# A change to a kernel

A Trainium2 kernel in Tile for eight cores. Each change is traced through the code before it is run; then its result is given, and at the end why.

## The inputs

From the reference program:

~~~python
kernel_name = 'mk_seq_preln_d1_jaxref_r8_ee266e'
~~~

The reference program's inputs, by name, type and shape, before any split over the cores:

~~~text
L0_attn_x: bfloat16 [16, 256, 256]
L0_attn_w_q_down: bfloat16 [192, 256]
L0_attn_q_norm_w: bfloat16 [192]
L0_attn_w_q_nope: bfloat16 [2048, 192]
L0_attn_w_q_rope: bfloat16 [1024, 192]
L0_attn_w_kv_down: bfloat16 [64, 256]
L0_attn_kv_norm_w: bfloat16 [64]
L0_attn_w_k_nope: bfloat16 [2048, 64]
L0_attn_w_v_up: bfloat16 [2048, 64]
L0_attn_w_k_rope: bfloat16 [64, 256]
L0_attn_w_o: bfloat16 [256, 2048]
L0_ffn_up_kernel: bfloat16 [256, 1024]
L0_ffn_up_bias: bfloat16 [1024]
L0_ffn_down_kernel: bfloat16 [1024, 256]
L0_ffn_down_bias: bfloat16 [256]
~~~

## The kernel

This version passes the check below. Lines that stand in the diff are not repeated here, as marked.

~~~python
from contextlib import ExitStack
import numpy as np
import ml_dtypes
import concourse.bass as bass
import concourse.tile as tile
from concourse import mybir
from concourse.kernels.custom_comms.mesh import tile_mesh_allgather_device
ALL = ("core_a", "core_b", "hbm")
GROUPS = [list(range(8))]
F32 = mybir.dt.float32
BF = mybir.dt.bfloat16
I32 = mybir.dt.int32
U16 = mybir.dt.uint16
AF = mybir.ActivationFunctionType
OP = mybir.AluOpType
AX = mybir.AxisListType
SHIFT = 55.0
SCALE = 192.0 ** -0.5
def input_shard_spec():
    return {
        "L0_attn_x": (ALL, None, None),
        "L0_attn_w_v_up": (ALL, None),
        "L0_attn_w_o": (None, ALL),
        "L0_ffn_up_kernel": (None, ALL),
        "L0_ffn_down_kernel": (ALL, None),
    }
def _tables():
    inv = 1.0 / 10000.0 ** (np.arange(0, 64, 2, dtype=np.float32) / 64.0)
    fr = np.arange(256, dtype=np.float32)[:, None] * inv[None, :]
    cos, sin = np.cos(fr), np.sin(fr)
    q = np.stack([np.tile(cos.T, (4, 1)), np.tile(sin.T, (4, 1))], axis=1)
    k = np.stack([cos.reshape(2, 128, 32), sin.reshape(2, 128, 32)], axis=0)
    k = k.transpose(2, 1, 0, 3)
    k = np.ascontiguousarray(k).astype(np.float32).reshape(128, 128)
    first = np.concatenate([np.eye(128).astype(ml_dtypes.bfloat16).view(np.float32), k], axis=1)
    return np.ascontiguousarray(first), q.astype(ml_dtypes.bfloat16)
def kernel(tc, ins, outs):
    nc = tc.nc
    out = outs[0]
    x = ins["L0_attn_x"]
    cst_np, qtab_np = _tables()
    cst_d = nc.inline_tensor(cst_np, name="cst")
    qtab_d = nc.inline_tensor(qtab_np, name="qtab")
    with (
        tc.sbuf_pool(name="const", bufs=1) as cp,
# ... lines 46 to 59 stand in the diff
            return pools["o"].tile(shape, dt, name=name, tag="o")
        pools = {}
        cst = C([128, 192], F32, "cst")
        ident = cst[:, 0:64].bitcast(BF)
        ktab = cst[:, 64:192].rearrange("p (t c d) -> p t c d", t=2, c=2)
        x_sb = C([128, 4, 256], BF, "x_sb")
        natq = C([96, 2, 256], BF, "natq")
        natk = C([128, 256], BF, "natk")
        wqp = C([128, 3104], BF, "wq")
        wq = wqp[:, 0:3072].rearrange("p (h e q) -> p h e q", h=8, e=2)
        wk_ = C([128, 8, 2, 64], BF, "wk_")
        wr = C([128, 8, 192], BF, "wr")
        qtab = C([128, 2, 256], BF, "qtab_sb")
        nw = C([128, 256], BF, "nw")
        upb = C([8, 128], BF, "upb")
        upw = C([128, 2, 128], BF, "upw")
        dnw = C([128, 256], BF, "dnw")
        wv = C([128, 2, 64], BF, "wv")
        wo = C([128, 2, 256], BF, "wo")
        dbias = C([128, 256], BF, "dbias")
        def row(name, n):
            return ins[name][:].rearrange("(a b) -> a b", a=1).broadcast_to([128, n])
        xr = x[:, :, :].rearrange("b (s p) h -> p (b s) h", p=128)
        nc.sync.dma_start(out=x_sb[:, 0:2, :], in_=xr[:, 0:2, :])
        nc.scalar.dma_start(out=cst[:], in_=cst_d[:, :])
        nc.sync.dma_start(out=natq[:], in_=ins["L0_attn_w_q_down"][:, :].rearrange("(a p) h -> p a h", p=96))
        nc.sync.dma_start(out=natk[0:64, :], in_=ins["L0_attn_w_kv_down"][:, :])
        nc.sync.dma_start(out=natk[64:128, :], in_=ins["L0_attn_w_k_rope"][:, :])
        nc.sync.dma_start(out=wr[:], in_=ins["L0_attn_w_q_rope"][:, :].rearrange("(r j) q -> r j q", j=8))
        nc.sync.dma_start(out=x_sb[:, 2:4, :], in_=xr[:, 2:4, :])
        nc.sync.dma_start(out=wq, in_=ins["L0_attn_w_q_nope"][:, :].rearrange("(h p e) q -> p h e q", p=128, e=2))
        nc.sync.dma_start(out=wk_[:], in_=ins["L0_attn_w_k_nope"][:, :].rearrange("(h p e) q -> p h e q", p=128, e=2))
        nc.gpsimd.dma_start(out=nw[:, 0:192], in_=row("L0_attn_q_norm_w", 192))
        nc.gpsimd.dma_start(out=nw[:, 192:256], in_=row("L0_attn_kv_norm_w", 64))
        nc.gpsimd.dma_start(out=dnw[:], in_=ins["L0_ffn_down_kernel"][:, :])
        nc.gpsimd.dma_start(out=upw[:], in_=ins["L0_ffn_up_kernel"][:, :].rearrange("(k p) f -> p k f", p=128))
        nc.sync.dma_start(out=qtab[:], in_=qtab_d[:, :, :])
        nc.sync.dma_start(out=wo[:], in_=ins["L0_attn_w_o"][:, :].rearrange("(k p) v -> p k v", p=128))
        nc.sync.dma_start(out=wv[:], in_=ins["L0_attn_w_v_up"][:, :].rearrange("(h v) l -> v h l", v=128))
        nc.sync.dma_start(out=upb[:], in_=ins["L0_ffn_up_bias"][:].rearrange("(a b) -> a b", a=8))
        nc.sync.dma_start(out=dbias[:], in_=row("L0_ffn_down_bias", 256))
        nshift = C([128, 1], F32, "nshift")
        eps5 = C([128, 1], F32, "eps5")
        eps6 = C([128, 1], F32, "eps6")
        nhalf = C([128, 4], F32, "nhalf")
        kt_tok = C([128, 4, 129], BF, "kt_tok")
        st = C([128, 4, 6], F32, "st")
        mv = C([128, 4, 2], F32, "mv")
        rs1 = C([128, 4], F32, "rs1")
        xn = C([128, 4, 256], BF, "xn")
        xnT = C([128, 2, 512], BF, "xnT")
        cqT = C([96, 2, 512], BF, "cqT")
        Kp = C([128, 512], BF, "Kp")
        ss = C([128, 4, 2], F32, "ss")
        rr = C([128, 4, 2], F32, "rr")
        wT = C([128, 2, 320], BF, "wT")
        junk = C([128, 256], BF, "junk")
        R = C([96, 2, 2, 16, 4, 8], BF, "R")
        M = C([96, 2, 1024], BF, "M")
        vcol = C([128, 8], F32, "vcol")
        pack = C([128, 768], BF, "pack")
        pall = C([128, 8, 768], BF, "pall")
        Qps, abs_, t1s, t3s = [], [], [], []
        for b in range(2):
            Qps.append(C([128, 4, 4, 256], BF, f"Qp{b}"))
            abs_.append(C([128, 2, 4, 256], BF, f"ab{b}"))
            t1s.append(C([128, 4, 256], BF, f"t1{b}"))
            t3s.append(C([128, 4, 256], BF, f"t3{b}"))
        def rsqrt_cols(dst, src, n, eps):
            nc.gpsimd.tensor_scalar(dst, src, eps, None, op0=OP.add)
            nc.gpsimd.tensor_tensor(dst, dst, nhalf[:, 0:n], op=OP.pow)
        def rsqrt_act(dst, src, n, eps):
# ... lines 132 to 139 stand in the diff
            rsqrt_act(rs1[:, 2 * b:2 * b + 2], mv[:, 2 * b:2 * b + 2, 1], 2, 1e-5)
            for t in (2 * b, 2 * b + 1):
# ... lines 142 to 167 stand in the diff
                    nc.tensor.matmul(prs[i], lhsT=xnT[:, kk, t * 128:t * 128 + 128], rhs=wT[:, kk, 0:256], start=(kk == 0), stop=(kk == 1))
            for i in range(2):
                t = 2 * b + i
                for kk in range(2):
                    nc.tensor.matmul(pk[:, i, :], lhsT=xnT[:, kk, t * 128:t * 128 + 128], rhs=wT[:, kk, 256:320], start=(kk == 0), stop=(kk == 1))
            return prs, pk
        def proj_norm(b, prs):
            for i in range(2):
                t = 2 * b + i
                nc.scalar.activation(junk[:, 0:192], prs[i][:, 0:192], AF.Square, scale=192.0 ** -0.5, accum_out=ss[:, t, 0:1])
                nc.scalar.activation(junk[:, 192:256], prs[i][:, 192:256], AF.Square, scale=0.125, accum_out=ss[:, t, 1:2])
            s2 = ss[:, 2 * b:2 * b + 2, :].rearrange("p t c -> p (t c)")
            r2 = rr[:, 2 * b:2 * b + 2, :].rearrange("p t c -> p (t c)")
            rsqrt_act(r2, s2, 4, 1e-6)
        def rope_k(b, pk):
            m1 = wk.tile([128, 2, 2, 32], F32, name="m1")
            m2 = wk.tile([128, 2, 2, 32], F32, name="m2")
            for i in range(2):
                prk = pk[:, i, :].rearrange("p (a d) -> p a d", a=2)
                cosb = ktab[:, i, 0:1, :].broadcast_to([128, 2, 32])
                sinb = ktab[:, i, 1:2, :].broadcast_to([128, 2, 32])
                nc.vector.tensor_tensor(m1[:, i], prk, cosb, op=OP.mult)
                nc.vector.tensor_tensor(m2[:, i], prk, sinb, op=OP.mult)
# ... lines 191 to 223 stand in the diff
                        ps = slice(64 * h2, 64 * h2 + 64)
                        o = J * 384 + e * 192 + c * 96
                        nc.tensor.matmul(pa[h2][:, J * 64:J * 64 + 64], lhsT=wqp[ps, o:o + 128], rhs=wk_[ps, J, e, :], start=(e == 0), stop=(e == 1))
            Mv = M[:, c, :].rearrange("p (j h l) -> p j h l", j=8, h=2)
            for h2 in range(2):
                nc.scalar.copy(Mv[:, :, h2, :], pa[h2][0:96, :].rearrange("p (j l) -> p j l", j=8))
        def rope_mm(b, g, dst):
            bs = slice(b * 256, b * 256 + 256)
            for a in range(2):
# ... lines 233 to 238 stand in the diff
            A, B = abs_[b][:, 0, gs, :], abs_[b][:, 1, gs, :]
            t1, t3 = t1s[b], t3s[b]
            cosb = qtab[:, 0:1, :].broadcast_to([128, 2, 256])
            sinb = qtab[:, 1:2, :].broadcast_to([128, 2, 256])
            t2 = wk.tile([128, 2, 256], BF, name="t2")
            t4 = wk.tile([128, 2, 256], BF, name="t4")
            Q = Qps[b]
            nc.vector.tensor_tensor(t1[:, gs], A, cosb, op=OP.mult)
            nc.vector.tensor_tensor(t2[:], B, sinb, op=OP.mult)
            if b == 0:
                def strips(a, ta, tb, op):
                    for h4 in range(4):
                        ps = slice(32 * h4, 32 * h4 + 32)
                        eng = nc.gpsimd if h4 == 3 else nc.vector
                        eng.tensor_tensor(Q[32 * a:32 * a + 32, h4, gs, :], ta[ps, gs], tb[ps], op=op)
                strips(0, t1, t2, OP.subtract)
                nc.vector.tensor_tensor(t3[:, gs], B, cosb, op=OP.mult)
# ... lines 256 to 280 stand in the diff
        hi = C([128, 512], BF, "hi")
        lo = C([128, 512], BF, "lo")
        lo2 = C([128, 512], BF, "lo2")
        g4 = C([128, 16, 32], BF, "g4")
        g5 = C([128, 4, 128], BF, "g5")
        sclb = C([128, 16], BF, "sclb")
        iscb = C([128, 16], BF, "iscb")
# ... lines 288 to 294 stand in the diff
                nc.tensor.transpose(pq[:, kk, :], upw[:, kk, :], ident)
            nc.vector.tensor_copy(wt_[:].rearrange("p a b -> p (a b)"), pq[:].rearrange("p a b -> p (a b)"))
        def quant_b():
            nc.vector.tensor_scalar(wa[:].rearrange("p a b -> p (a b)").bitcast(U16), wtf, 0x7FFF, None, op0=OP.bitwise_and)
            amax = C([128, 16], F32, "amax")
            nc.vector.tensor_reduce(amax[:], wa[:], axis=AX.X, op=OP.max)
# ... lines 301 to 312 stand in the diff
            nc.vector.tensor_scalar(lo[:], qf, 0.25, 0.5, op0=OP.is_ge, op1=OP.mult)
            nc.vector.tensor_scalar(lo2[:], qf, 0.75, 0.5, op0=OP.is_ge, op1=OP.mult)
            nc.vector.tensor_scalar(hi[:], qf, 1.0, None, op0=OP.max)
            nc.vector.tensor_scalar(hi[:].bitcast(U16), hi[:].bitcast(U16), 0x20, None, op0=OP.add)
            nc.vector.tensor_scalar(hi[:].bitcast(U16), hi[:].bitcast(U16), 0xFFC0, None, op0=OP.bitwise_and)
            nc.vector.tensor_scalar(hi[:], hi[:], 6.0, -1.0, op0=OP.min, op1=OP.add)
            nc.vector.tensor_scalar(g5f, wtf, 0x8000, None, op0=OP.bitwise_and)
# ... lines 320 to 416 stand in the diff
                    for hi_ in range(2):
                        for kt in range(2):
                            nc.tensor.matmul(
# ... lines 420 to 517 stand in the diff
            eng = nc.sync if r % 2 else nc.scalar
            eng.dma_start(
                out=out[2 * r:2 * r + 2, :, :].rearrange("b (s p) h -> p (b s) h", p=128),
                in_=yall[:, r, :].rearrange("p (t h) -> p t h", t=4),
            )
~~~

## The check

Each version is built for the chip and then run in the instruction-level simulator with its race detector on. The run must end, and the outputs must be finite and agree with the reference within bounds. A version can fail by a data race, a semaphore race, a deadlock, NaN or inf, wrong values, a read of memory that it has not written, or a refusal by the build. The simulator fills memory that was never written with NaN and refuses most reads of bytes that still belong to an earlier tile. Tile gives a tile its slot at its first write; tiles of one tag take their slots in the order in which the code first writes them, while other ready work may be reordered; a deadlock over slots is found when the kernel is built.

## Change 1, to the kernel above

~~~diff
--- before.py
+++ after.py
@@ -46,14 +46,12 @@
         tc.sbuf_pool(name="work", bufs=2) as wk,
         ExitStack() as stack,
     ):
-        pre_cm = tc.psum_pool(name="pre", bufs=8)
-        pre = pre_cm.__enter__()
+        early = ExitStack()
+        banks = [early.enter_context(tc.psum_pool(name=f"bank{i}", bufs=1)) for i in range(8)]
         def C(shape, dt, name):
             return cp.tile(shape, dt, name=name)
-        def psp(shape, dt, name):
-            if "m" in pools:
-                return psm(shape, dt, name)
-            return pre.tile(shape, dt, name=name, tag="p")
+        def bank(i, shape, dt, name):
+            return banks[i].tile(shape, dt, name=name, tag="p")
         def psm(shape, dt, name):
             return pools["m"].tile(shape, dt, name=name, tag="m")
         def pso(shape, dt, name):
@@ -132,8 +130,9 @@
             lt = wk.tile([128, n], F32, name="lt")
             nc.scalar.activation(lt[:], src, AF.Ln, bias=(eps5 if eps == 1e-5 else eps6)[:], scale=1.0)
             nc.scalar.activation(dst, lt[:], AF.Exp, scale=-0.5)
-        def ln1_stats(b):
-            for t in (2 * b, 2 * b + 1):
+        def ln1_stats(b, parts=(0, 1)):
+            for i in parts:
+                t = 2 * b + i
                 nc.vector.bn_stats(st[:, t, :], x_sb[:, t, :])
                 nc.vector.bn_aggr(mv[:, t, :], st[:, t, :])
         def ln1_apply(b):
@@ -142,26 +141,21 @@
                 nc.vector.tensor_scalar(xn[:, t, :], x_sb[:, t, :], mv[:, t, 0:1], rs1[:, t:t + 1], op0=OP.subtract, op1=OP.mult)
         def down_weights():
             for kk in range(2):
-                p = psp([128, 320], BF, "wTp")
+                p = bank(1 + kk, [128, 320], BF, "wTp")
                 cs = slice(kk * 128, kk * 128 + 128)
                 for a in range(2):
                     nc.tensor.transpose(p[:, a * 96:a * 96 + 96], natq[:, a, cs], ident[0:96, 0:96])
                 nc.tensor.transpose(p[:, 192:320], natk[:, cs], ident)
                 nc.scalar.copy(wT[:, kk, :], p[:])
         def x_transposed(b):
-            p = psp([128, 2, 256], BF, "xnTp")
+            p = bank(4, [128, 2, 256], BF, "xnTp")
             for i in range(2):
                 for kk in range(2):
                     nc.tensor.transpose(p[:, kk, i * 128:i * 128 + 128], xn[:, 2 * b + i, kk * 128:kk * 128 + 128], ident)
             nc.vector.tensor_copy(xnT[:, :, b * 256:b * 256 + 256], p[:])
-        def proj_mm(b):
-            prs = []
-            if b == 0:
-                prs = [psp([128, 256], F32, "pr")[:] for _ in range(2)]
-                pk = psp([128, 2, 64], F32, "prk")
-            else:
-                prs = [pso([128, 256], F32, "pr")[:] for _ in range(2)]
-                pk = psm([128, 2, 64], F32, "prk")
+        def proj_mm(b, bk):
+            prs = [bank(bk[i], [128, 256], F32, "pr")[:] for i in range(2)]
+            pk = bank(bk[2], [128, 2, 64], F32, "prk")
             for i in range(2):
                 t = 2 * b + i
                 for kk in range(2):
@@ -191,33 +185,33 @@
             kk_ = kt_tok[:, 2 * b:2 * b + 2, :]
             nc.gpsimd.tensor_tensor(kk_[:, :, 0:32], m1[:, :, 0, :], m2[:, :, 1, :], op=OP.subtract)
             nc.gpsimd.tensor_tensor(kk_[:, :, 32:64], m1[:, :, 1, :], m2[:, :, 0, :], op=OP.add)
+        cqs = [C([128, 192], BF, f"cq{t}") for t in range(4)]
         def latents_q(b, prs):
-            p2 = psp([96, 2, 256], BF, "p2")
-            for i in range(2):
-                cq = wk.tile([128, 192], BF, name="cq")
-                nc.vector.scalar_tensor_tensor(cq[:], prs[i][:, 0:192], rr[:, 2 * b + i, 0:1], nw[:, 0:192], op0=OP.mult, op1=OP.mult)
+            for i in range(2):
+                nc.vector.scalar_tensor_tensor(cqs[2 * b + i][:], prs[i][:, 0:192], rr[:, 2 * b + i, 0:1], nw[:, 0:192], op0=OP.mult, op1=OP.mult)
+        def latents_qT(b, p2):
+            for i in range(2):
                 for c in range(2):
-                    nc.tensor.transpose(p2[:, c, i * 128:i * 128 + 128], cq[:, c * 96:c * 96 + 96], ident)
+                    nc.tensor.transpose(p2[:, c, i * 128:i * 128 + 128], cqs[2 * b + i][:, c * 96:c * 96 + 96], ident)
             nc.vector.tensor_copy(cqT[:, :, b * 256:b * 256 + 256], p2[:])
         def latents_kv(b, prs):
             for i in range(2):
                 t = 2 * b + i
                 nc.vector.scalar_tensor_tensor(kt_tok[:, t, 64:128], prs[i][:, 192:256], rr[:, t, 1:2], nw[:, 192:256], op0=OP.mult, op1=OP.mult)
-        def keys(b):
-            p3 = psp([128, 256], BF, "p3")
+        def keys(b, p3):
             for i in range(2):
                 nc.tensor.transpose(p3[:, i * 128:i * 128 + 128], kt_tok[:, 2 * b + i, 0:128], ident)
             nc.scalar.copy(Kp[:, b * 256:b * 256 + 256], p3[:])
-        def rope_weights_mm(c):
-            pb = psp([96, 8, 128], BF, "pb")
+        def rope_weights_mm(c, bk):
+            pb = bank(bk, [96, 8, 128], BF, "pb")
             for j in range(8):
                 nc.tensor.transpose(pb[:, j, :], wr[:, j, c * 96:c * 96 + 96], ident)
             return pb
         def rope_weights_out(c, a, pb, copy):
             sv = pb[:].rearrange("p j (h a d) -> p a h d j", h=16, a=2)
             copy(R[:, c, a], sv[:, a])
-        def absorbed_weights(c):
-            pa = [psp([128, 512], F32, "pa") for _ in range(2)]
+        def absorbed_weights(c, bk):
+            pa = [bank(i, [128, 512], F32, "pa") for i in bk]
             for J in range(8):
                 for e in range(2):
                     for h2 in range(2):
@@ -233,6 +227,8 @@
                 for c in range(2):
                     l = R[:, c, a, 4 * g:4 * g + 4].rearrange("p h d j -> p (h d j)")
                     nc.tensor.matmul(dst[:, a, :], lhsT=l, rhs=cqT[:, c, bs], start=(c == 0), stop=(c == 1))
+            return dst
+        def rope_out(b, g, dst):
             nc.scalar.copy(abs_[b][:, :, g, :], dst)
         def rope_rot(b, g2):
             gs = slice(2 * g2, 2 * g2 + 2)
@@ -256,25 +252,26 @@
                 nc.vector.tensor_tensor(t4[:], A, sinb, op=OP.mult)
                 strips(1, t3, t4, OP.add)
             else:
-                nc.gpsimd.tensor_tensor(t3[:, gs], B, cosb, op=OP.mult)
-                nc.gpsimd.tensor_tensor(t4[:], A, sinb, op=OP.mult)
+                eng = nc.gpsimd if g2 else nc.vector
+                eng.tensor_tensor(t3[:, gs], B, cosb, op=OP.mult)
+                eng.tensor_tensor(t4[:], A, sinb, op=OP.mult)
                 nc.vector.tensor_tensor(t1[:, gs], t1[:, gs], t2[:], op=OP.subtract)
-                nc.vector.tensor_tensor(t3[:, gs], t3[:, gs], t4[:], op=OP.add)
-                if g2 == 1:
-                    for h4 in range(4):
-                        ps = slice(32 * h4, 32 * h4 + 32)
-                        nc.sync.dma_start(out=Q[0:32, h4], in_=t1[ps])
-                        nc.sync.dma_start(out=Q[32:64, h4], in_=t3[ps])
-        def latent(b, jj, dst):
+                eng.tensor_tensor(t3[:, gs], t3[:, gs], t4[:], op=OP.add)
+                for h4 in range(4):
+                    ps = slice(32 * h4, 32 * h4 + 32)
+                    nc.sync.dma_start(out=Q[0:32, h4, gs], in_=t1[ps, gs])
+                    nc.sync.dma_start(out=Q[32:64, h4, gs], in_=t3[ps, gs])
+        def latent_mm(b, jj, dst):
             bs = slice(b * 256, b * 256 + 256)
             for j in range(2):
                 J = jj * 2 + j
                 for c in range(2):
                     nc.tensor.matmul(dst[:, j, :], lhsT=M[:, c, J * 128:J * 128 + 128], rhs=cqT[:, c, bs], start=(c == 0), stop=(c == 1))
+            return dst
+        def latent_out(b, jj, dst, copy):
             Q2 = Qps[b][:, :, jj, :].rearrange("p (j e) q -> p e j q", e=2)
-            cp_ = nc.vector.tensor_copy if b and jj % 2 else nc.scalar.copy
             for e in range(2):
-                cp_(Q2[64:128, e], dst[64 * e:64 * e + 64])
+                copy(Q2[64:128, e], dst[64 * e:64 * e + 64])
         wt_ = C([128, 16, 32], BF, "wt_")
         wa = C([128, 16, 32], BF, "wa")
         qa = C([128, 16, 32], BF, "qa")
@@ -288,7 +285,7 @@
         g5f = g5[:].rearrange("p a b -> p (a b)").bitcast(U16)
         wtf = wt_[:].rearrange("p a b -> p (a b)").bitcast(U16)
         def quant_a():
-            pq = psp([128, 4, 128], BF, "pq")
+            pq = bank(1, [128, 4, 128], BF, "pq")
             for kk in range(2):
                 nc.tensor.transpose(pq[:, 2 + kk, :], dnw[:, kk * 128:kk * 128 + 128], ident)
             for kk in range(2):
@@ -301,12 +298,8 @@
             nc.vector.tensor_scalar(amax[:], amax[:], 1e-30, None, op0=OP.max)
             p2e = C([128, 16], F32, "p2e")
             nc.vector.tensor_scalar(p2e[:].bitcast(I32), amax[:].bitcast(I32), 0x7F800000, None, op0=OP.bitwise_and)
-            scl = C([128, 16], F32, "scl")
-            nc.vector.tensor_scalar(scl[:], p2e[:], 0.25, None, op0=OP.mult)
-            isc = C([128, 16], F32, "isc")
-            nc.vector.reciprocal(isc[:], scl[:])
-            nc.gpsimd.tensor_copy(sclb[:], scl[:])
-            nc.gpsimd.tensor_copy(iscb[:], isc[:])
+            nc.vector.tensor_scalar(sclb[:], p2e[:], 0.25, None, op0=OP.mult)
+            nc.vector.reciprocal(iscb[:], sclb[:])
             nc.gpsimd.tensor_tensor(qa[:], wa[:], iscb[:].unsqueeze(2).broadcast_to([128, 16, 32]), op=OP.mult)
         def quant_c():
             qf = qa[:].rearrange("p a b -> p (a b)")
@@ -320,97 +313,115 @@
             nc.gpsimd.tensor_tensor(lo[:], lo[:], lo2[:], op=OP.add)
             nc.gpsimd.tensor_tensor(hi[:], hi[:], lo[:], op=OP.add)
             nc.gpsimd.tensor_tensor(g4[:], hi[:].rearrange("p (a b) -> p a b", a=16), sclb[:].unsqueeze(2).broadcast_to([128, 16, 32]), op=OP.mult)
-        def quant_d():
+        def quant_d(pz):
             nc.vector.tensor_tensor(g5f, g5f, g4[:].rearrange("p a b -> p (a b)").bitcast(U16), op=OP.bitwise_or)
-            pz = pso([128, 4, 128], BF, "pz")
             for kk in range(4):
                 nc.tensor.transpose(pz[:, kk, :], g5[:, kk, :], ident)
             nc.vector.tensor_copy(pack[:, 0:512], pz[:].rearrange("p a b -> p (a b)"))
-        def value_weights():
-            pw = pso([128, 2, 256], BF, "pw")
+        woT = C([128, 2, 256], BF, "woT")
+        def value_weights_a(pw):
             for h in range(2):
                 for kk in range(2):
                     nc.tensor.transpose(pw[:, h, kk * 128:kk * 128 + 128], wo[:, kk, h * 128:h * 128 + 128], ident)
-            woT = C([128, 2, 256], BF, "woT")
             nc.vector.tensor_copy(woT[:], pw[:])
-            pn = pso([128, 256], F32, "pn")
+        def value_weights_b(pn):
             nc.tensor.matmul(pn[0:64, :], lhsT=wv[:, 0, :], rhs=woT[:, 0, :], start=True, stop=True)
             nc.tensor.matmul(pn[64:128, :], lhsT=wv[:, 1, :], rhs=woT[:, 1, :], start=True, stop=True)
             nc.scalar.copy(pack[:, 512:768], pn[:])
+        def up_bias(vps):
+            nc.tensor.transpose(vps[:], upb[:], ident[0:8, 0:8])
+            nc.vector.tensor_copy(vcol[:], vps[:])
         warm = C([128, 512], BF, "warm")
         def keep_warm(n):
-            pwm = psp([128, 512], F32, "pwm")
+            pwm = bank(7, [128, 512], F32, "pwm")
             for _ in range(n):
                 nc.tensor.matmul(pwm[:], lhsT=warm[:, 0:128], rhs=warm[:], start=True, stop=True)
         ET = mybir.EngineType
-        with tc.manual_schedule(engines={ET.PE, ET.Activation, ET.DVE, ET.Pool}):
-            nc.scalar.preload_act_table_set("natural_log_exp_and_others")
-            nc.vector.memset(warm[:], 0.0)
-            nc.vector.memset(eps5[:], 1e-5)
-            nc.vector.memset(eps6[:], 1e-6)
-            nc.vector.memset(nshift[:], -SHIFT)
-            nc.vector.memset(wqp[:, 3072:3104], 0.0)
-            nc.gpsimd.memset(nhalf[:], -0.5)
-            nc.gpsimd.memset(kt_tok[:, :, 128:129], 1.0)
-            keep_warm(5)
-            ln1_stats(0)
-            ln1_apply(0)
-            down_weights()
-            keep_warm(1)
-            x_transposed(0)
-            pbs = [rope_weights_mm(0)]
-            prs0, pk0 = proj_mm(0)
-            for a in range(2):
-                rope_weights_out(0, a, pbs[0], nc.vector.tensor_copy)
-            pbs.append(rope_weights_mm(1))
-            proj_norm(0, prs0)
-            for a in range(2):
-                rope_weights_out(1, a, pbs[1], nc.scalar.copy)
-            keep_warm(4)
-            latents_q(0, prs0)
-            latents_kv(0, prs0)
-            rope_k(0, pk0)
-            for g in range(2):
-                rope_mm(0, g, psp([128, 2, 256], F32, "pr2")[:])
-            absorbed_weights(0)
-            absorbed_weights(1)
-            keys(0)
-            for g in range(2, 4):
-                rope_mm(0, g, psp([128, 2, 256], F32, "pr2")[:])
-            rope_rot(0, 0)
-            for jj in range(2):
-                latent(0, jj, psp([128, 2, 256], F32, "pl")[:])
-        pre_cm.__exit__(None, None, None)
+        stack.enter_context(tc.manual_schedule(engines={ET.PE, ET.Activation, ET.DVE, ET.Pool}))
+        nc.scalar.preload_act_table_set("natural_log_exp_and_others")
+        nc.vector.memset(warm[:], 0.0)
+        nc.vector.memset(eps5[:], 1e-5)
+        nc.vector.memset(eps6[:], 1e-6)
+        nc.vector.memset(nshift[:], -SHIFT)
+        nc.vector.memset(wqp[:, 3072:3104], 0.0)
+        nc.gpsimd.memset(nhalf[:], -0.5)
+        nc.gpsimd.memset(kt_tok[:, :, 128:129], 1.0)
+        V = nc.vector.tensor_copy
+        A = nc.scalar.copy
+        HB = [128, 2, 256]
+        keep_warm(5)
+        ln1_stats(0)
+        ln1_apply(0)
+        down_weights()
+        keep_warm(1)
+        x_transposed(0)
+        ln1_stats(1, (0,))
+        pb0 = rope_weights_mm(0, 5)
+        prs0, pk0 = proj_mm(0, (6, 3, 0))
+        for a in range(2):
+            rope_weights_out(0, a, pb0, V)
+        ln1_stats(1, (1,))
+        quant_a()
+        pb1 = rope_weights_mm(1, 2)
+        proj_norm(0, prs0)
+        for a in range(2):
+            rope_weights_out(1, a, pb1, A)
+        keep_warm(2)
+        latents_q(0, prs0)
+        latents_qT(0, bank(4, [96, 2, 256], BF, "p2"))
+        latents_kv(0, prs0)
+        rope_k(0, pk0)
+        ln1_apply(1)
+        r0 = rope_mm(0, 0, bank(5, HB, F32, "pr2")[:])
+        r1 = rope_mm(0, 1, bank(7, HB, F32, "pr2")[:])
+        rope_out(0, 0, r0)
+        rope_out(0, 1, r1)
+        absorbed_weights(0, (1, 2))
+        x_transposed(1)
+        rope_rot(0, 0)
+        absorbed_weights(1, (6, 3))
+        keys(0, bank(0, [128, 256], BF, "p3"))
+        r2 = rope_mm(0, 2, bank(5, HB, F32, "pr2")[:])
+        r3 = rope_mm(0, 3, bank(7, HB, F32, "pr2")[:])
+        rope_out(0, 2, r2)
+        rope_out(0, 3, r3)
+        l0 = latent_mm(0, 0, bank(1, HB, F32, "pl")[:])
+        l1 = latent_mm(0, 1, bank(2, HB, F32, "pl")[:])
+        latent_out(0, 0, l0, A)
+        latent_out(0, 1, l1, A)
+        quant_b()
+        prs1, pk1 = proj_mm(1, (4, 5, 3))
+        rope_k(1, pk1)
+        rope_rot(0, 1)
+        early.close()
         ps_s = stack.enter_context(tc.psum_pool(name="ps_s", bufs=2, reuse_waits="tile"))
         pools["o"] = stack.enter_context(tc.psum_pool(name="ps_o", bufs=2, reuse_waits="tile"))
         pools["m"] = stack.enter_context(tc.psum_pool(name="ps_m", bufs=2, reuse_waits="tile"))
-        def shards_out():
-            quant_d()
-            value_weights()
-            vps = pso([128, 8], BF, "vps")
-            nc.tensor.transpose(vps[:], upb[:], ident[0:8, 0:8])
-            nc.vector.tensor_copy(vcol[:], vps[:])
-            tile_mesh_allgather_device(tc, pall[:], pack[:], "R p f -> S p R f", replica_groups=GROUPS)
         rl = C([128, 2, 4, 2, 4], F32, "rl")
         x2 = C([128, 4, 256], F32, "x2")
         xn2 = C([128, 4, 256], BF, "xn2")
         xn2T = C([128, 2, 512], BF, "xn2T")
         y = C([128, 4, 256], BF, "y")
-        last_exp = [None]
-        def attend(b, grp, OT):
-            g2, hp = grp // 2, grp % 2
-            Qp = Qps[b]
-            P = wk.tile([128, 2, 2, 2, 256], BF, name="P", bufs=3)
-            for kt in range(2):
-                sc = ps_s.tile([128, 2, 512], F32, name="sc", tag="s")
-                for i in range(2):
-                    nc.tensor.matmul(
-                        sc[:, i, :], lhsT=Kp[:, b * 256 + kt * 128:b * 256 + kt * 128 + 128],
-                        rhs=Qp[:, 2 * hp + i, 2 * g2:2 * g2 + 2, :].rearrange("p g q -> p (g q)"),
-                        start=True, stop=True,
-                    )
-                last_exp[0] = nc.scalar.activation(P[:, kt].rearrange("p h g q -> p (h g q)"), sc[:].rearrange("p h q -> p (h q)"), AF.Exp, bias=nshift[:], scale=SCALE)
-            On = wk.tile([128, 2, 4, 64], BF, name="On")
+        OT0 = C([128, 8, 256], BF, "OT0")
+        OT1 = C([128, 8, 256], BF, "OT1")
+        OTs = (OT0, OT1)
+        Ps = {}
+        Ons = {}
+        def S(k, kt):
+            b, g2, hp = k // 4, k % 4 // 2, k % 2
+            if kt == 0:
+                Ps[k] = wk.tile([128, 2, 2, 2, 256], BF, name="P", bufs=3)
+            sc = ps_s.tile([128, 2, 512], F32, name="sc", tag="s")
+            for i in range(2):
+                nc.tensor.matmul(
+                    sc[:, i, :], lhsT=Kp[:, b * 256 + kt * 128:b * 256 + kt * 128 + 128],
+                    rhs=Qps[b][:, 2 * hp + i, 2 * g2:2 * g2 + 2, :].rearrange("p g q -> p (g q)"),
+                    start=True, stop=True,
+                )
+            nc.scalar.activation(Ps[k][:, kt].rearrange("p h g q -> p (h g q)"), sc[:].rearrange("p h q -> p (h q)"), AF.Exp, bias=nshift[:], scale=SCALE)
+        def AV(k):
+            b, P = k // 4, Ps[k]
+            Ons[k] = wk.tile([128, 2, 4, 64], BF, name="On", bufs=3)
             for qt in range(2):
                 o = pso([128, 4, 65], F32, "o")
                 for gi in range(2):
@@ -420,98 +431,156 @@
                                 o[:, 2 * gi + hi_, :], lhsT=P[:, kt, hi_, gi, qt * 128:qt * 128 + 128],
                                 rhs=kt_tok[:, 2 * b + kt, 64:129], start=(kt == 0), stop=(kt == 1),
                             )
-                r = rl[:, b, grp, qt, :]
+                r = rl[:, b, k % 4, qt, :]
                 nc.vector.reciprocal(r, o[:, :, 64])
-                nc.vector.tensor_tensor(On[:, qt, :, :], o[:, :, 0:64], r.unsqueeze(2).broadcast_to([128, 4, 64]), op=OP.mult)
+                nc.vector.tensor_tensor(Ons[k][:, qt, :, :], o[:, :, 0:64], r.unsqueeze(2).broadcast_to([128, 4, 64]), op=OP.mult)
+        def T(k):
+            b, g2, hp = k // 4, k % 4 // 2, k % 2
             pt = psm([128, 2, 2, 128], BF, "pt")
             for gi in range(2):
                 for qt in range(2):
-                    nc.tensor.transpose(pt[:, gi, qt, :], On[:, qt, 2 * gi:2 * gi + 2, :].rearrange("p h l -> p (h l)"), ident)
-            OTv = OT[:].rearrange("p (g h) q -> p g h q", h=2)
+                    nc.tensor.transpose(pt[:, gi, qt, :], Ons[k][:, qt, 2 * gi:2 * gi + 2, :].rearrange("p h l -> p (h l)"), ident)
+            OTv = OTs[b][:].rearrange("p (g h) q -> p g h q", h=2)
             nc.vector.tensor_copy(OTv[:, 2 * g2:2 * g2 + 2, hp, :], pt[:].rearrange("p j a q -> p j (a q)"))
         st2 = C([128, 4, 6], F32, "st2")
         mv2 = C([128, 4, 2], F32, "mv2")
         rs2 = C([128, 4], F32, "rs2")
-        def oproj_mm(po, OT, qt, J, first, last):
-            nc.tensor.matmul(po, lhsT=OT[:, J, qt * 128:qt * 128 + 128], rhs=pall[:, J, 512:768], start=first, stop=last)
-        def ln2(b, pos, rsqrt):
+        def oproj_mm(po, b, qt, J, first, last):
+            nc.tensor.matmul(po, lhsT=OTs[b][:, J, qt * 128:qt * 128 + 128], rhs=pall[:, J, 512:768], start=first, stop=last)
+        def oproj_group(po, k):
+            g2, hp = k % 4 // 2, k % 2
+            for qt in range(2):
+                for gi in range(2):
+                    oproj_mm(po[:, qt, :], 1, qt, 4 * g2 + 2 * gi + hp, k == 4 and gi == 0 and qt == 0, k == 7 and gi == 1 and qt == 1)
+        def ln2_a(b, po, rsqrt):
+            for qt in range(2):
+                t = 2 * b + qt
+                nc.vector.tensor_tensor(x2[:, t, :], po[:, qt, :], x_sb[:, t, :], op=OP.add)
+                nc.vector.bn_stats(st2[:, t, :], x2[:, t, :])
+                nc.vector.bn_aggr(mv2[:, t, :], st2[:, t, :])
+            rsqrt(rs2[:, 2 * b:2 * b + 2], mv2[:, 2 * b:2 * b + 2, 1], 2, 1e-5)
+            for qt in range(2):
+                t = 2 * b + qt
+                nc.vector.tensor_scalar(xn2[:, t, :], x2[:, t, :], mv2[:, t, 0:1], rs2[:, t:t + 1], op0=OP.subtract, op1=OP.mult)
+            for qt in range(2):
+                t = 2 * b + qt
+                nc.gpsimd.tensor_tensor(x2[:, t, :], x2[:, t, :], dbias[:], op=OP.add)
+        def ln2_b(b):
             p = psm([128, 2, 256], BF, "xnTp2")
             for qt in range(2):
                 t = 2 * b + qt
-                nc.vector.tensor_tensor(x2[:, t, :], pos[qt], x_sb[:, t, :], op=OP.add)
-                nc.vector.bn_stats(st2[:, t, :], x2[:, t, :])
-                nc.vector.bn_aggr(mv2[:, t, :], st2[:, t, :])
-                rsqrt(rs2[:, t:t + 1], mv2[:, t, 1:2], 1, 1e-5)
-                nc.vector.tensor_scalar(xn2[:, t, :], x2[:, t, :], mv2[:, t, 0:1], rs2[:, t:t + 1], op0=OP.subtract, op1=OP.mult)
                 for kk in range(2):
                     nc.tensor.transpose(p[:, kk, qt * 128:qt * 128 + 128], xn2[:, t, kk * 128:kk * 128 + 128], ident)
-                nc.gpsimd.tensor_tensor(x2[:, t, :], x2[:, t, :], dbias[:], op=OP.add)
             nc.vector.tensor_copy(xn2T[:, :, b * 256:b * 256 + 256], p[:])
-        def ffn(b):
+        hTs = [C([128, 8, 256], BF, f"hT{b}") for b in range(2)]
+        def up(b, f4):
             bs = slice(b * 256, b * 256 + 256)
-            hT = wk.tile([128, 8, 256], BF, name="hT")
-            for f2 in range(4):
-                pu = psm([128, 2, 256], F32, "pu")
-                for i in range(2):
-                    f = 2 * f2 + i
-                    for kk in range(2):
-                        nc.tensor.matmul(pu[:, i, :], lhsT=pall[:, f, kk * 128:kk * 128 + 128], rhs=xn2T[:, kk, bs], start=(kk == 0), stop=(kk == 1))
-                with tc.issue_after(last_exp[0].ins):
-                    for i in range(2):
-                        f = 2 * f2 + i
-                        nc.scalar.activation(hT[:, f, :], pu[:, i, :], AF.Gelu_apprx_tanh, bias=vcol[:, f:f + 1], scale=1.0)
-            for qt in range(2):
-                t = 2 * b + qt
-                pd = pso([128, 256], F32, "pd")
-                for f in range(8):
-                    nc.tensor.matmul(pd[:], lhsT=hT[:, f, qt * 128:qt * 128 + 128], rhs=pall[:, f, 256:512], start=(f == 0), stop=(f == 7))
-                nc.vector.tensor_tensor(y[:, t, :], pd[:], x2[:, t, :], op=OP.add)
-        OT0 = C([128, 8, 256], BF, "OT0")
-        OT1 = C([128, 8, 256], BF, "OT1")
-        rope_rot(0, 1)
-        for jj in range(2, 4):
-            latent(0, jj, psm([128, 2, 256], F32, "pl")[:])
-        attend(0, 0, OT0)
-        ln1_stats(1)
-        ln1_apply(1)
-        x_transposed(1)
-        prs1, pk1 = proj_mm(1)
+            pu = ps_s.tile([128, 4, 256], F32, name="pu", tag="s")
+            for i in range(4):
+                f = 4 * f4 + i
+                for kk in range(2):
+                    nc.tensor.matmul(pu[:, i, :], lhsT=pall[:, f, kk * 128:kk * 128 + 128], rhs=xn2T[:, kk, bs], start=(kk == 0), stop=(kk == 1))
+            return pu
+        def gelu(b, f4, pu):
+            for i in range(4):
+                f = 4 * f4 + i
+                nc.scalar.activation(hTs[b][:, f, :], pu[:, i, :], AF.Gelu_apprx_tanh, bias=vcol[:, f:f + 1], scale=1.0)
+        def down(b, qt):
+            t = 2 * b + qt
+            pd = pso([128, 256], F32, "pd")
+            for f in range(8):
+                nc.tensor.matmul(pd[:], lhsT=hTs[b][:, f, qt * 128:qt * 128 + 128], rhs=pall[:, f, 256:512], start=(f == 0), stop=(f == 7))
+            nc.vector.tensor_tensor(y[:, t, :], pd[:], x2[:, t, :], op=OP.add)
+        S(0, 0)
+        l2 = latent_mm(0, 2, psm(HB, F32, "pl")[:])
         proj_norm(1, prs1)
+        S(0, 1)
+        l3 = latent_mm(0, 3, psm(HB, F32, "pl")[:])
         latents_q(1, prs1)
-        rope_k(1, pk1)
         latents_kv(1, prs1)
-        keys(1)
-        attend(0, 1, OT0)
-        quant_a()
-        quant_b()
-        for g in range(4):
-            rope_mm(1, g, psm([128, 2, 256], F32, "pr2")[:])
-            if g % 2:
-                rope_rot(1, g // 2)
-        attend(0, 2, OT0)
+        S(1, 0)
+        latent_out(0, 2, l2, A)
+        latents_qT(1, psm([96, 2, 256], BF, "p2"))
+        AV(0)
+        S(1, 1)
+        latent_out(0, 3, l3, A)
+        r0 = rope_mm(1, 0, psm(HB, F32, "pr2")[:])
         quant_c()
-        for jj in range(4):
-            latent(1, jj, psm([128, 2, 256], F32, "pl")[:])
-        shards_out()
-        attend(0, 3, OT0)
-        attend(1, 0, OT1)
-        po0 = psm([128, 2, 256], F32, "po")
+        S(2, 0)
+        rope_out(1, 0, r0)
+        T(0)
+        AV(1)
+        r1 = rope_mm(1, 1, psm(HB, F32, "pr2")[:])
+        S(2, 1)
+        rope_out(1, 1, r1)
+        T(1)
+        rope_rot(1, 0)
+        r2 = rope_mm(1, 2, psm(HB, F32, "pr2")[:])
+        S(3, 0)
+        rope_out(1, 2, r2)
+        AV(2)
+        r3 = rope_mm(1, 3, psm(HB, F32, "pr2")[:])
+        S(3, 1)
+        rope_out(1, 3, r3)
+        T(2)
+        quant_d(psm([128, 4, 128], BF, "pz"))
+        rope_rot(1, 1)
+        l0 = latent_mm(1, 0, psm(HB, F32, "pl")[:])
+        latent_out(1, 0, l0, A)
+        AV(3)
+        l1 = latent_mm(1, 1, psm(HB, F32, "pl")[:])
+        latent_out(1, 1, l1, V)
+        keys(1, psm([128, 256], BF, "p3"))
+        value_weights_a(psm([128, 2, 256], BF, "pw"))
+        T(3)
+        value_weights_b(psm([128, 256], F32, "pn"))
+        tile_mesh_allgather_device(tc, pall[:], pack[:], "R p f -> S p R f", replica_groups=GROUPS)
+        l2 = latent_mm(1, 2, psm(HB, F32, "pl")[:])
+        S(4, 0)
+        latent_out(1, 2, l2, A)
+        l3 = latent_mm(1, 3, psm(HB, F32, "pl")[:])
+        S(4, 1)
+        latent_out(1, 3, l3, V)
+        up_bias(psm([128, 8], BF, "vps"))
+        S(5, 0)
+        AV(4)
+        S(5, 1)
+        T(4)
+        S(6, 0)
+        po0 = psm(HB, F32, "po")
         for qt in range(2):
             for J in range(8):
-                oproj_mm(po0[:, qt, :], OT0, qt, J, J == 0, J == 7)
-        ln2(0, [po0[:, 0, :], po0[:, 1, :]], rsqrt_act)
-        attend(1, 1, OT1)
-        po1 = psm([128, 2, 256], F32, "po")
-        for grp in range(4):
-            if grp > 1:
-                attend(1, grp, OT1)
-            for qt in range(2):
-                for gi in range(2):
-                    J = 2 * (2 * (grp // 2) + gi) + grp % 2
-                    oproj_mm(po1[:, qt, :], OT1, qt, J, grp == 0 and gi == 0 and qt == 0, grp == 3 and gi == 1 and qt == 1)
-        ln2(1, [po1[:, 0, :], po1[:, 1, :]], rsqrt_cols)
-        ffn(0)
-        ffn(1)
+                oproj_mm(po0[:, qt, :], 0, qt, J, J == 0, J == 7)
+        AV(5)
+        S(6, 1)
+        ln2_a(0, po0, rsqrt_act)
+        T(5)
+        S(7, 0)
+        ln2_b(0)
+        po1 = psm(HB, F32, "po")
+        AV(6)
+        oproj_group(po1, 4)
+        S(7, 1)
+        T(6)
+        oproj_group(po1, 5)
+        u0 = up(0, 0)
+        AV(7)
+        gelu(0, 0, u0)
+        oproj_group(po1, 6)
+        u1 = up(0, 1)
+        T(7)
+        oproj_group(po1, 7)
+        gelu(0, 1, u1)
+        ln2_a(1, po1, rsqrt_cols)
+        down(0, 0)
+        down(0, 1)
+        ln2_b(1)
+        u0 = up(1, 0)
+        gelu(1, 0, u0)
+        u1 = up(1, 1)
+        gelu(1, 1, u1)
+        down(1, 0)
+        down(1, 1)
         yall = C([128, 8, 1024], BF, "yall")
         tile_mesh_allgather_device(tc, yall[:], y[:].rearrange("p t h -> p (t h)"), "R p f -> S p R f", replica_groups=GROUPS)
         for r in range(8):
~~~

### Trace

1. The hunks, in order.
- `pre` (8 slots, one tag) becomes eight one-slot pools `bank0` to `bank7`; `psp` becomes `bank(i, ...)`.
- `ln1_stats` takes `parts`; `down_weights` uses banks 1, 2; `x_transposed` bank 4; `proj_mm` the banks passed to it.
- `cq` becomes four constant tiles `cqs`; `latents_q` is split; `keys`, `rope_weights_mm` and `absorbed_weights` take a tile or banks.
- `rope_mm` and `latent` are split into matmul and copy; `rope_rot` for b=1 changes engine and sends Q by halves.
- `quant_a` uses bank 1; `quant_b` writes `sclb`, `iscb` directly in bf16; `quant_d`, `value_weights` and `up_bias` take tiles.
- `manual_schedule` is entered on `stack`, so it covers the rest; `early.close()` stands before `ps_s`, `ps_o`, `ps_m`.
- `attend` becomes S, AV, T; `ln2` and `ffn` are split; `pu` moves to tag "s"; all calls are reordered.

2. Space in PSUM. Eight early pools of one padded bank each are 8 banks. Tiles of the largest size, such as `pb` (8*128*2 = 2048 bytes) and `pa` (512*4 = 2048), fit exactly. Later, `sc` is 2*512*4 = 4096 bytes, so `ps_s` takes 4 banks, with `ps_o` 2 and `ps_m` 2: 8 in all. `pu` is 4*256*4 = 4096, the same slot size, and each 256-column output stays in one bank.

3. Can a one-slot bank block itself in program order? It is enough that the last reader of each previous tile comes earlier than the next tile.
- Bank 0: `pk0`, read in `rope_k(0)`; then `p3`.
- Bank 1: `wTp`, `pq`, `pa`, `l0`; the first three are read inside their own functions.
- Bank 2: `wTp`, `pb1` (read by `rope_weights_out(1, ...)`), `pa`, `l1`.
- Bank 3: `prs0[1]`, last read in `latents_kv(0)`; `pa`; `pk1`.
- Bank 4: `xnTp`, `p2`, `xnTp`, `prs1[0]`.
- Bank 5: `pb0`, `r0` (read by `rope_out(0, 0, r0)`), `r2`, `prs1[1]`.
- Bank 6: `prs0[0]`, `pa`. Bank 7: `pwm` three times, `r1`, `r3`.
No bank has a successor traced before its predecessor's last read.

4. `early.close()` runs while `prs1` is still to be read by `proj_norm(1, prs1)`, `latents_q(1, prs1)` and `latents_kv(1, prs1)`. Can a new tile overwrite it? If the new pools lie in opening order, banks 0 to 3 go to `ps_s`, 4 and 5 to `ps_o`, 6 and 7 to `ps_m`. `prs1` is in 4 and 5. The first `ps_o` tile is `o` in `AV(0)`, traced after all three readers. `pk1`, in bank 3, is read by `rope_k(1, pk1)` before the close.

5. Does anything order the DVE reads in `latents_kv(1)` before the PE writes of `AV(0)`? Engine order alone does not. Tile traces accesses, then generates each tile's release after tracing, dependent on all accessors; scheduling happens when the context exits. Late reads therefore count as accessors, and `reuse_waits="tile"` asks the new tiles to wait on the old ones. The printed lines do not show whether the builder objects to use of a tile after its pool closes; that stays a residual risk.

6. `ps_m` has two slots. The tiles in order: `l2`, `l3`, `p2` (after `latent_out(0, 2)`), `r0` (after `latent_out(0, 3)`), T0, `r1`, T1, `r2`, `r3`, T2 and so on. In the middle, `r3` is copied out before T2, then `pz`, `l0`, `l1`, `p3`, `pw`, T3, `pn`, `l2`, `l3`, `vps`, T4, `po0`, T5, `xnTp2`. `xnTp2` follows `ln2_a(0, po0, ...)`, so `po0` is finished.
The end is `po1`, T6, T7, `xnTp2`. `po1` is not released until `ln2_a(1, po1, ...)`, which needs T7. Would T7 be made to wait for `po1`? Under strict rotation it would, and this would be a cycle. Slots come from a free pool, however, and T6's slot is free after its `tensor_copy`. The old code also held `po1` while groups 2 and 3 allocated `pt` in the same two slots. No cycle follows.

7. `ps_s`: every `sc` is read by its own exp directly. `S(7,0)`, `S(7,1)`, `up(0,0)`, `up(0,1)`, `up(1,0)`, `up(1,1)` come in turn; `gelu(0,0,u0)` precedes `up(0,1)`, and both gelus of b=0 precede `up(1,0)`. `ps_o` tiles are read within AV or `down`.

8. `P` has three buffers. `S(3,0)` reuses P0 after `AV(0)`; `S(5,0)` P2 after `AV(2)`; `S(7,0)` P4 after `AV(4)`. `On` has three too: `AV(3)` follows T0 and `AV(7)` follows T4.

9. Are Q and K written before S reads them? `S(0,0)` needs g = 0, 1: `rope_rot(0,0)` and `latent_out(0,0/1)` come before. `S(2,0)` needs g = 2, 3: `rope_rot(0,1)` and `latent_out(0,2/3)` come before. `S(4,0)` needs `keys(1)`, `rope_rot(1,0)` and latents 0, 1 of b=1, all earlier. `S(6,0)` needs `rope_rot(1,1)` and latents 2, 3; these are earlier. The DMAs `Q[0:32, h4, gs]` and `t1[ps, gs]` are both 32 by 2 by 256, and two calls cover g = 0..3.

10. First half data. `ln1_stats(1, (0,))` gives t=2 and `(1,)` gives t=3, both before `ln1_apply(1)`. `x_transposed(1)` follows it. `cqs[2]`, `cqs[3]` are written by `latents_q(1, prs1)` before `latents_qT(1, ...)`. `wt_` is filled by `quant_a` before `quant_b`. `woT` is created before `value_weights_a` fills it. The top-level `A` is not what `rope_rot` uses, since `A, B =` there is local.

11. Quantization: `p2e` keeps only exponent bits, so p2e/4 is a power of two, exact in bf16. Its reciprocal is again a power of two; with amax at least 1e-30 both stay in range. No accumulation is narrowed.

12. Accumulation flags. The Trainium skill's PSUM page says a `first_mm` clears a whole bank's bits over the quadrants written. In `po1` only k=4, gi=0, qt=0 starts; qt=1 then finds clear bits and overwrites, later ones add. J = 4*g2 + 2*gi + hp matches the index T writes. In `po0`, qt=0 finishes before qt=1 starts. In `pu` each i closes before the next.

13. LN2 and the tail. `rsqrt_act` with n=2 reads `mv2[:, 2b:2b+2, 1]`, the form `ln1_apply` uses; `nhalf` has 4 columns for `rsqrt_cols`. GpSimd touches only SBUF there. Gelus follow the last exp, and `ln2_a(1)` uses GpSimd, not Ln. `vcol` is written by `up_bias` before gelu; `pack` is complete before the gather. `pall` readers follow the gather.

14. The gathers now stand inside `manual_schedule`. The body of `tile_mesh_allgather_device` is not printed. All inputs it needs are traced before it, so in-order engines do not wait on later work visible here.

15. SBUF growth is 4*384 bytes for `cqs` and one more `On` of 1024, less two `cq` buffers and `scl`, `isc`; `hT` keeps two copies. This is small.

16. Weighing: no fault is found. The riskiest access is the read of `prs1` after `early.close()`; it closes on `latents_kv(1, prs1)` being traced before `AV(0)` first writes `ps_o`, with releases covering all accessors. Next is T7 beside `po1`, closed by free-pool slots. The forecast is that it passes.

Verdict before the run: it passes the check (chance of passing: 70 in 100).

### Result

The version was refused by the build.

~~~text
ValueError: Not accumulating in float32! This might be a precision bug. Fix or silence `with nc.allow_low_precision(reason=...):`
~~~

## Trying a fix

The message refuses an instruction whose result is not float32 where the builder demands float32; it names no line or tile. In `quant_b` the change turned `nc.vector.reciprocal(isc[:], scl[:])`, with both tiles F32, into `nc.vector.reciprocal(iscb[:], sclb[:])`, whose output is BF. It is the likely cause: the other printed reciprocal writes `rl`, which is F32, the matmuls write F32 tiles, only transposes write BF PSUM tiles, and `ss` and `amax` are F32. The `sclb` line is a `tensor_scalar`, a form that already wrote BF in `xn`. Short of silencing the check, a repair that keeps the reciprocal must give it an F32 output and still fill `iscb`. Inverting `p2e`, already F32, and multiplying by 4.0 into `iscb` gives 1/(p2e/4) exactly, since `p2e` is a power of two, and keeps the direct bf16 writes. No other printed reciprocal has the slip.

~~~diff
--- before.py
+++ after.py
@@ -300,5 +300,7 @@
             nc.vector.tensor_scalar(p2e[:].bitcast(I32), amax[:].bitcast(I32), 0x7F800000, None, op0=OP.bitwise_and)
             nc.vector.tensor_scalar(sclb[:], p2e[:], 0.25, None, op0=OP.mult)
-            nc.vector.reciprocal(iscb[:], sclb[:])
+            isc = C([128, 16], F32, "isc")
+            nc.vector.reciprocal(isc[:], p2e[:])
+            nc.vector.tensor_scalar(iscb[:], isc[:], 4.0, None, op0=OP.mult)
             nc.gpsimd.tensor_tensor(qa[:], wa[:], iscb[:].unsqueeze(2).broadcast_to([128, 16, 32]), op=OP.mult)
         def quant_c():
~~~

The reciprocal now reads and writes F32, and only a `tensor_scalar` rounds to BF, as the `sclb` line does. `isc` adds 64 bytes per partition, which the kernel before the change also held. The build stopped early, so a later fault may still show: the reads of `prs1` after `early.close()`, the slot order of `po1` and `pt` in `ps_m`, or the gathers inside `manual_schedule`. These weigh more than the patch itself. Chance of passing: 62 in 100.

The patched version passed the check.

The run confirms that the build accepts `isc` in F32 with `tensor_scalar` narrowing into `iscb`; the patched version was not run on a chip. The patch cures the fault for the check. It meets a rule of the builder and mends no wrong value, since the values are powers of two, exact in bf16 as well. Because it changed the reciprocal's input from `sclb` to `p2e` as well as its output, it does not test the output dtype alone. Given up is the single-instruction route to `iscb`: the F32 tile `isc` comes back, and the narrowing is again a separate instruction, now on VectorE where the kernel before the change used a Pool `tensor_copy`.

## Why change 1 failed

The deciding rule, taken from the message and the passing run, is that the builder wants a float32 output from `reciprocal` unless `nc.allow_low_precision` is given. That the output rather than the input dtype decides is read from the message's wording, since the patch made both F32. The rule goes by dtype, not by whether the values are exact. Before the change `isc` was F32, and a Pool `tensor_copy` narrowed it afterwards, which met the rule.

On a chip. The build refuses this version, so no program exists and nothing reaches a chip.

The trace in hindsight. Step 11 showed rightly that the values are powers of two, but closed with "No accumulation is narrowed", as if the builder's low-precision check went by what an instruction sums. It never set the dtype of `iscb`, printed as BF, against the old line `nc.vector.reciprocal(isc[:], scl[:])` with `isc` F32. The check's description names a refusal by the build as a failure but not this rule; the diff removes exactly the float32 intermediate, and the other printed reciprocal, `nc.vector.reciprocal(r, o[:, :, 64])`, writes the F32 tile `rl`. That contrast was the warning before the run.

The question in step 4, use of `prs1` after `early.close()`, is settled for the check by the patched version, which keeps it and passes. The same run bears out step 6 on T7 beside `po1`: no deadlock over slots was found.

To carry over. When a change removes a float32 intermediate and lets `reciprocal` write a bf16 tile directly, compare the output dtype with the builder's low-precision check, even where the values are exact in bf16.
